# A change to a kernel

A Trainium2 kernel in raw Bass. Each change is traced through the code before it is run; then its result is given, and at the end why.

## The inputs

From the reference program:

~~~python
kernel_name = 'mk_recurrent_d1_jaxref_r8_f075e5'
~~~

The reference program's inputs, by name, type and shape:

~~~text
L0_attn_x: float32 [2, 1024, 128]
L0_attn_W_in: float32 [384, 128]
L0_attn_conv_w: float32 [192, 4]
L0_attn_conv_b: float32 [192]
L0_attn_W_gates: float32 [384, 192]
L0_attn_b_gates: float32 [384]
L0_attn_forget_base: float32 [192]
L0_attn_W_out: float32 [128, 192]
L0_ffn_Wqkv: float32 [6, 128, 3072]
L0_ffn_q_scale: float32 [6, 64]
L0_ffn_k_scale: float32 [6, 64]
L0_ffn_Wo: float32 [6, 1024, 128]
L0_ffn_ln_g: float32 [6, 128]
L0_ffn_ln_b: float32 [6, 128]
L0_ffn_W1: float32 [6, 128, 682]
L0_ffn_b1: float32 [6, 682]
L0_ffn_W2: float32 [6, 341, 128]
L0_ffn_b2: float32 [6, 128]
~~~

## The kernel

This version passes the check below. Parts that the changes do not touch are left out, as marked.

~~~python
import math
from contextlib import ExitStack
import numpy as np
import concourse.bass as bass
# ... lines 5 to 10 stand in the diff
P = 128
B, SEQ, DIM = 2, 1024, 128
TILES = SEQ // P
HIDDEN, CONV_K = 192, 4
HID_LO, HID_HI = P, HIDDEN - P
DEPTH, HEADS, DH, WINDOW = 6, 16, 64, 32
INNER = HEADS * DH
HP = HEADS // 2
# ... lines 19 to 21 left out
MASKED = -1e30
LN_EPS = 1e-5
NORM_FLOOR_SQ = 1e-24
STEPS = DEPTH * TILES
LOOP = 6
DRAIN = 5
COLS = 512
SM_G, SM_B, SM_B2, SM_VAL, SM_GATE = 0, 1, 2, 3, 6
SMALL = 9
def valid(step):
    return not isinstance(step, int) or 0 <= step < STEPS
def valid(step):
    return not isinstance(step, int) or 0 <= step < STEPS
# ... lines 35 to 66 left out
def fill(order, i, what):
# ... lines 68 to 70 left out
    full = order(LOOP)
# ... lines 72 to 75 left out
def build(nc, a):
    with ExitStack() as ctx:
        def sb(name, shape, dt=F32):
            return ctx.enter_context(nc.sbuf_tensor(name, shape, dt))
        def sem(name):
            return ctx.enter_context(nc.semaphore(name))
        x = sb("x", [P, B, 1 + SEQ])
        xmid = sb("xmid", [P, B, 1 + SEQ])
# ... lines 84 to 91 left out
def recurrent_branch(nc, a, x, branch, ident, eps_col, s_const, w):
    with ExitStack() as ctx:
        def sb(name, shape, dt=F32):
            return ctx.enter_context(nc.sbuf_tensor(name, shape, dt))
        def sem(name):
            return ctx.enter_context(nc.semaphore(name))
# ... lines 98 to 130 left out
        s_xh, s_conv, s_f, s_i, s_al, s_a2, s_be, s_g = (sem("r_xh"), sem("r_conv"), sem("r_forget"), sem("r_input"),
                                                         sem("r_alpha"), sem("r_alpha_sq"), sem("r_beta"), sem("r_gate"))
        s_dr, s_h = sem("r_drive"), sem("r_h")
        s_out = sem("r_branch")
# ... lines 135 to 141 left out
        with nc.Block() as block:
            @block.sync
            def _(sp):
# ... lines 145 to 157 left out
                sp.dma_start(w.rot[:, :, :], a["rot"]).then_inc(w.consts, 16)
                sp.dma_start(w.scales[:, :, :].rearrange("p l d -> p (l d)"), a["scales"].partition_broadcast(P)).then_inc(w.consts, 16)
                sp.dma_start(w.mask[:, :, :], a["mask"]).then_inc(w.consts, 16)
                sp.dma_start(w.first[:, :, :], a["first"]).then_inc(w.consts, 16)
                w.load_first(sp)
            @block.gpsimd
            def _(pool):
                nc.gpsimd.memset(eps_col[:, :], LN_EPS).then_inc(s_set, 1)
                nc.gpsimd.memset(one_col[:, :], 1e-6).then_inc(s_set, 1)
                nc.gpsimd.memset(xh[:, :, 0:CONV_K - 1], 0.0).then_inc(s_set, 1)
                nc.gpsimd.memset(x[:, :, 0:1], 0.0).then_inc(s_set, 1)
# ... lines 169 to 174 stand in the diff
                for t in range(NT):
                    dve.wait_ge(s_x[t // PART], 16)
                    v.bn_stats(stats[:, t, :], xt[:, t, :]).then_inc(s_st, 1)
# ... lines 178 to 181 left out
                v.tensor_scalar(ve[:, :], mv[:, :, 1], LN_EPS, None, ALU.add).then_inc(s_ve, 1)
                dve.wait_ge(s_y0, 1)
                v.tensor_tensor(nw[:, :], rstd[:, :], rstd[:, :], ALU.mult).then_inc(s_nw, 1)
                dve.wait_ge(s_nw, 1)
                v.tensor_tensor(nw[:, :], nw[:, :], ve[:, :], ALU.mult).then_inc(s_nw, 1)
                dve.wait_ge(s_nw, 2)
                v.tensor_scalar(nw[:, :], nw[:, :], -0.5, 1.5, ALU.mult, ALU.add).then_inc(s_nw, 1)
                dve.wait_ge(s_nw, 3)
                v.tensor_tensor(rstd[:, :], rstd[:, :], nw[:, :], ALU.mult).then_inc(s_nw, 1)
                dve.wait_ge(s_nw, 4)
                for t in range(NT):
                    v.tensor_scalar(xt[:, t, :], xt[:, t, :], mv[:, t, 0:1], rstd[:, t:t + 1],
                                    ALU.subtract, ALU.mult).then_inc(s_xn, 1)
# ... lines 195 to 255 left out
            def _(act):
# ... lines 257 to 291 left out
            def _(pe):
                mm = nc.tensor.matmul
# ... lines 294 to 308 left out
                def from_y(c0, b):
                    hi = slice(HID_HI * b, HID_HI * (b + 1))
                    for half in range(2):
                        cols = slice(half * COLS, (half + 1) * COLS)
# ... lines 313 to 329 left out
                for b in range(B):
                    pe.wait_ge(s_i, 3)
                    pe.wait_ge(s_h, 4 + 2 * b)
                    hi = slice(HID_HI * b, HID_HI * (b + 1))
                    for half in range(2):
                        cols = slice(half * COLS, (half + 1) * COLS)
                        mm(ps[:, 2 * b + half, :], wo_lo[:, :], gate[:, b, cols], start=True, stop=False)
                        m = mm(ps[:, 2 * b + half, :], wo_hi[hi, :], gate[hi, 2, cols], start=False, stop=True)
# ... lines 338 to 340 left out
def layer_tiles(nc, ctx, a, xmid):
    def sb(name, shape, dt=F32):
        return ctx.enter_context(nc.sbuf_tensor(name, shape, dt))
    def sem(name):
        return ctx.enter_context(nc.semaphore(name))
# ... lines 346 to 352 stand in the diff
    w.ln_gb = sb("ln_gb", [P, SM_B2])
    w.b2 = sb("b2", [P, 2])
# ... lines 355 to 362 stand in the diff
    w.v_own = per_stream("v_own", [P, INNER])
    w.v_back = per_stream("v_back", [P, INNER])
    w.qbd = sb("qbd", [P, HP, 4, 2, WINDOW])
# ... lines 366 to 377 stand in the diff
        sp.dma_start(w.ln_gb[:, :], a["small"][l, :, 0:SM_B2]).then_inc(w.gb_in, 16)
    def load_w1(sp, l):
        sp.dma_start(w.w1[:, :], a["W1"][l, :, :]).then_inc(w.w1_in, 16)
    def load_b1(sp, l):
        sp.dma_start(w.b1[:, :], a["small"][l, :, SM_VAL:SMALL]).then_inc(w.w1_in, 16)
    def load_w2(sp, l):
        sp.dma_start(w.w2[:, 0:2, :], a["W2"][l, 0:2 * P, :].rearrange("(c p) n -> p c n", p=P)).then_inc(w.w2_in, 16)
        sp.dma_start(w.w2[0:FF - 2 * P, 2, :], a["W2"][l, 2 * P:FF, :]).then_inc(w.w2_in, 16)
# ... lines 386 to 399 stand in the diff
            g.memset(w.v_own[b][:, :], 0.0)
            g.memset(w.v_back[b][:, :], 0.0)
        g.memset(w.qbd[:, :, :, :, :], 0.0)
        g.memset(w.pbd[:, :, :, :, :, :], 0.0)
        g.memset(xmid[:, :, 0:1], 0.0)
        g.memset(w.ones[:, :], 1.0)
# ... lines 406 to 412 stand in the diff
        def sb(name, shape, dt=F32):
            return ctx.enter_context(nc.sbuf_tensor(name, shape, dt))
        def sem(name):
# ... lines 416 to 425 stand in the diff
        t2 = sb("t2", [P, 2 * INNER])
        qkr = per_stream("qkr", [P, 2 * INNER])
        v_new = per_stream("v_new", [P, INNER])
        pr = per_stream("pr", [P, HP, 2, 2 * WINDOW])
        rmax, rsum, rrec = (per_stream(n, [P, 2 * HP]) for n in ("rmax", "rsum", "rrec"))
        oT = sb("oT", [P, HP, 2, 2 * WINDOW])
        fx, fc, fsq, fxn, diag = (sb(n, [P, B, P]) for n in ("fx", "fc", "fsq", "fxn", "diag"))
        hid = sb("hid", [P, len(FF_CHUNKS), B, P])
        ps_qn = [ctx.enter_context(nc.psum_tensor(f"ps_qn{i}", [P, COLS], F32)) for i in range(2)]
        ps_tr = [ctx.enter_context(nc.psum_tensor(f"ps_tr{i}", [P, COLS], F32)) for i in range(2)]
        ps_s = ctx.enter_context(nc.psum_tensor("ps_s", [P, HP, 2, 2 * WINDOW], F32))
# ... lines 437 to 451 stand in the diff
        s_full, s_read = sem("scores_filled"), sem("scores_read")
        max_ready, shifted, exp_ready, sum_ready, rec_ready, probs_ready = map(streams, (
            "max_ready", "shifted", "exp_ready", "sum_ready", "rec_ready", "probs_ready"))
        fx_ready, diag_ready, fxn_ready, gel_ready = map(sem, (
            "fx_ready", "diag_ready", "fxn_ready", "gelu_ready"))
        NEWTON = 11
        def layer_of(step):
            return step // TILES
        def cols(step, lead):
# ... lines 461 to 466 stand in the diff
        def wait_fill(eng, sems, order, i, what):
            if exists(order, i, what):
                bank, n = fill(order, i, what)
                eng.wait_ge(sems[bank], n)
        def ring_free(eng, done, bank, count):
# ... lines 472 to 486 stand in the diff
                def move_v(i, b):
                    j = i - 1
                    if not valid(j):
                        return
                    if isinstance(j, int) and j == 0:
                        sp.wait_ge(cleared, 1)
                    else:
                        wait_fill(sp, pv_full, pv_order, i, ("pv", b, 1))
                    sp.dma_start(v_back[b][0:WINDOW, :], v_own[b][P - WINDOW:P, :]).then_inc(v_carried[b], 16)
                    wait_fill(sp, qn_done, qn_order, j, ("qkv", b, 5))
                    sp.dma_start(v_back[b][WINDOW:P, :], v_new[b][0:P - WINDOW, :]).then_inc(v_moved[b], 16)
                    sp.wait_ge(v_carried[b], (j + 1) * 16)
                    sp.dma_start(v_own[b][:, :], v_new[b][:, :]).then_inc(v_moved[b], 16)
                def load_next_wqkv(l):
                    i = l * TILES + TILES - 1
                    wait_fill(sp, qn_full, qn_order, i, ("qkv", 1, 1))
# ... lines 503 to 510 stand in the diff
                    again = 0 < l < DEPTH
                    for b in range(B):
# ... lines 513 to 525 left out
                    if again:
                        wait_fill(sp, qn_full, qn_order, i + 3, ("up", 2))
# ... lines 528 to 548 left out
                    else:
                        move_v(i + TILES - 1, 1)
            @block.tensor
            def _(pe):
                mm, tr = nc.tensor.matmul, nc.tensor.transpose
                def flat(t):
                    return t[:, :, :].rearrange("p b t -> p (b t)")
                def next_bank(i, what):
                    bank, n = fill(qn_order, i, what)
                    ring_free(pe, qn_done, bank, n)
                    return bank
                def qkv(i, b, chunks):
                    if not valid(i):
# ... lines 562 to 572 stand in the diff
                        return
                    pe.wait_ge(probs_ready[b], j + 1)
                    for f in range(2):
                        bank, n = fill(tr_order, i, ("probs", b, f))
                        ring_free(pe, tr_done, bank, n)
                        for m in range(4):
                            last = tr(ps_tr[bank][:, m * P:(m + 1) * P],
                                      pr[b][:, 4 * f + m, :, :].rearrange("p u k -> p (u k)"), ident[:, :])
                        last.then_inc(tr_full[bank], 1)
                def transpose_qk(i, b, k):
# ... lines 583 to 586 left out
                    for f in (2 * k, 2 * k + 1):
                        bank, n = fill(tr_order, i, ("qk", b, f))
                        ring_free(pe, tr_done, bank, n)
                        for m in range(4):
                            last = tr(ps_tr[bank][:, m * P:(m + 1) * P], qkr[b][:, (4 * f + m) * P:(4 * f + m + 1) * P],
                                      ident[:, :])
                        last.then_inc(tr_full[bank], 1)
                def scores(i, b):
# ... lines 595 to 599 left out
                    if b:
                        pe.wait_ge(s_read, 2 * j + 1)
                    else:
                        wait_prev(pe, s_read, 2 * j, j)
                    for hp in range(HP):
                        for u in range(2):
                            for odd in range(2):
                                w = 2 * u + odd
                                last = mm(ps_s[64 * odd:64 * odd + 64, hp, u, :],
# ... lines 609 to 611 left out
                def probs_v(i, b):
# ... lines 613 to 617 left out
                    for f in range(2):
# ... lines 619 to 621 left out
                        for m in range(8):
                            hp, odd = 4 * f + m // 2, m % 2
                            v = (v_own if odd else v_back)[b]
                            for h in range(2):
                                head = 2 * hp + h
                                last = mm(ps_pv[bank][DH * h:DH * (h + 1), m * DH:(m + 1) * DH], v[:, head * DH:(head + 1) * DH],
                                          pbd[:, hp, odd, h, :, :].rearrange("p u q -> p (u q)"), start=True, stop=True)
                        last.then_inc(pv_full[bank], 1)
                def out_projection(i, b):
# ... lines 631 to 635 left out
                    if valid(j):
# ... lines 637 to 639 left out
                        for hp in range(HP):
                            last = mm(ps_pv[bank][:, 0:P], wo[:, hp, :], oT[:, hp, :, :].rearrange("p a c -> p (a c)"),
                                      start=(hp == 0), stop=(hp == HP - 1))
                    if b == 0 and valid(m):
                        pe.wait_ge(w2_in, (layer_of(m) + 1) * 32)
                        wait_fill(pe, qn_done, qn_order, i - 1, ("up", 2))
                        for c, (r, w) in enumerate(FF_CHUNKS):
                            last = mm(ps_pv[bank][:, DOWN], w2[0:w, c, :], hid[0:w, c, :, :].rearrange("p b t -> p (b t)"),
                                      start=(c == 0), stop=(c == len(FF_CHUNKS) - 1))
                    if b == 0 and valid(n):
                        wait_fill(pe, qn_done, qn_order, i, "centre")
                        for s in range(B):
                            last = mm(ps_pv[bank][:, VAR + s:VAR + s + 1], fsq[:, s, :], mean_col[:, :], start=True, stop=True)
                    if b == 0 or not valid(n):
                        last.then_inc(pv_full[bank], 1)
                def ffn_broadcast(i):
# ... lines 656 to 660 left out
                    mm(ps_pv[bank][:, DOWN], ones[:, :], flat(diag), start=True, stop=True).then_inc(pv_full[bank], 1)
                def ffn_centre(i):
# ... lines 663 to 665 left out
                    pe.wait_ge(fx_ready, n + 1)
                    bank = next_bank(i, "centre")
                    mm(ps_qn[bank][:, 0:B * P], centre_w[:, :], flat(fx), start=True, stop=True).then_inc(qn_full[bank], 1)
                def ffn_up(i, c):
# ... lines 670 to 672 left out
                    if c == 0:
                        pe.wait_ge(w1_in, (layer_of(m) + 1) * 32)
                        pe.wait_ge(fxn_ready, m + 1)
                    r, w = FF_CHUNKS[c]
                    bank = next_bank(i, ("up", c))
# ... lines 678 to 684 stand in the diff
                    if b == 0:
                        ffn_centre(i)
                    qkv(i, b, (2, 3))
                    out_projection(i, b)
                    transpose_qk(i, b, 0)
                    if b == 0:
                        qkv(i, b, (4,))
                    else:
                        ffn_up(i, 0)
                    transpose_qk(i, b, 1)
                    if b == 0:
                        qkv(i, b, (5,))
                    else:
                        ffn_up(i, 1)
                    scores(i, b)
                    if b == 1:
                        qkv(i, b, (4, 5))
                        ffn_up(i, 2)
                        ffn_broadcast(i)
                pe.wait_ge(cleared, 1)
                pe.wait_ge(centre_ready, 1)
                steps(pe, half)
            @block.scalar
            def _(act):
# ... lines 709 to 711 left out
                def evac_probs(i, b):
# ... lines 713 to 717 left out
                    for k in range(2):
                        bank, n = fill(tr_order, i, ("probs", b, k))
                        act.wait_ge(tr_full[bank], n)
                        for u in range(2):
                            rows = slice(DH * u, DH * (u + 1))
                            last = f(pbd[rows, 4 * k:4 * k + 4, :, :, u, :].rearrange("p m a h q -> p (m a h) q"),
# ... lines 724 to 753 left out
                def evac_qk(i, b):
# ... lines 755 to 761 left out
                    for k in range(2):
                        bank, n = fill(tr_order, i, ("qk", b, k))
                        act.wait_ge(tr_full[bank], n)
                        for h in range(2):
                            rows = slice(DH * h, DH * (h + 1))
                            last = f(qbd[rows, 4 * k:4 * k + 4, :, h, :],
                                     ps_tr[bank][rows, :].rearrange("p (m w q) -> p m w q", m=4, w=4), ACT.Copy)
                        last.then_inc(tr_done[bank], 1)
                    act.wait_ge(k_carried[b], j + 1)
                    for k in range(2):
                        bank, n = fill(tr_order, i, ("qk", b, 2 + k))
                        act.wait_ge(tr_full[bank], n)
                        f(kT[b][:, 4 * k:4 * k + 4, WINDOW:],
                          ps_tr[bank][:, :].rearrange("p (m t) -> p m t", m=4), ACT.Copy).then_inc(tr_done[bank], 1)
# ... lines 776 to 780 left out
                def ffn_square(i):
# ... lines 782 to 785 left out
                    act.wait_ge(qn_full[bank], k)
# ... lines 787 to 791 left out
                    f(fsq[:, :, :].rearrange("p b t -> p (b t)"), ps_qn[bank][:, 0:B * P], ACT.Square).then_inc(qn_done[bank], 1)
                def ffn_gelu(i, c):
# ... lines 794 to 797 left out
                    act.wait_ge(qn_full[bank], k)
                    if c == 0 and not (isinstance(m, int) and m == 0):
                        wait_fill(act, pv_full, pv_order, i, ("out", 0))
# ... lines 801 to 807 stand in the diff
                    if b == 0:
                        ffn_square(i)
                    evac_qkv(i, b, (2, 3))
                    if b == 0:
# ... lines 812 to 817 stand in the diff
                        ffn_gelu(i, 1)
# ... lines 819 to 824 stand in the diff
            def _(dve):
                v = nc.vector
                def shift_in(i, b):
                    if not valid(i):
# ... lines 829 to 836 stand in the diff
                    for c in (2, 3):
                        wait_fill(dve, qn_done, qn_order, s, ("qkv", b, c))
                    wait_prev(dve, newton[b], NEWTON * s, s)
                    v.tensor_reduce(ss[b][:, 0:2 * HEADS], sq[b][:, :].rearrange("p (h d) -> p h d", d=DH),
                                    AX.X, ALU.add).then_inc(ss_sum[b], 1)
                def floor(s, b):
                    if not valid(s):
                        return
                    dve.wait_ge(ss_sum[b], s + 1)
                    v.tensor_scalar(ss[b][:, 0:2 * HEADS], ss[b][:, 0:2 * HEADS], NORM_FLOOR_SQ, None,
                                    ALU.max).then_inc(ss_ready[b], 1)
                def sine(s, b, k):
# ... lines 849 to 855 left out
                    for c in (2 * k, 2 * k + 1):
                        wait_fill(dve, qn_done, qn_order, s, ("qkv", b, c))
                    part = slice(k * INNER, (k + 1) * INNER)
                    swapped = qk[b][:, part].rearrange("p (h s d) -> p h s d", s=2, d=DH // 2)[:, :, ::-1, :]
                    v.tensor_tensor(t2[:, part].rearrange("p (h s d) -> p h s d", s=2, d=DH // 2), swapped,
                                    tab[:, 2 * k + 1:2 * k + 2, :].rearrange("p o (s d) -> p o s d", s=2)
                                    .broadcast_to([P, HEADS, 2, DH // 2]), ALU.mult).then_inc(rotated[b], 1)
                def cosine(s, b, k):
# ... lines 864 to 867 left out
                    v.tensor_tensor(src, src, tab[:, 2 * k:2 * k + 1, :].broadcast_to([P, HEADS, DH]),
                                    ALU.mult).then_inc(rotated[b], 1)
                def inverse_root(s, b, n, k):
                    lo = 0 if valid(s) else 2 * HEADS
                    hi = 2 * HEADS + B if b == 0 and valid(n) else 2 * HEADS
# ... lines 873 to 875 left out
                    if k > 0:
                        dve.wait_ge(newton[b], NEWTON * s + k)
                    if k == 0:
                        if valid(s):
                            dve.wait_ge(ss_ready[b], s + 1)
# ... lines 881 to 885 left out
                    elif k == 1:
                        ins = v.tensor_scalar(y.bitcast(I32), y.bitcast(I32), -1.0, float(0x5f3759df), ALU.mult, ALU.add)
                    elif k % 3 == 2:
                        ins = v.tensor_tensor(t, y, y, ALU.mult)
                    elif k % 3 == 0:
                        ins = v.scalar_tensor_tensor(t, t, -0.5, w, ALU.mult, ALU.mult)
                    else:
                        ins = v.scalar_tensor_tensor(y, t, 1.5, y, ALU.add, ALU.mult)
                    ins.then_inc(newton[b], 1)
                def carry_k(i, b):
                    j = i - 1
                    if not valid(j):
# ... lines 898 to 904 stand in the diff
                    dve.wait_ge(s_full, 2 * j + b + 1)
# ... lines 906 to 912 stand in the diff
                    dve.wait_ge(s_read, 2 * j + b + 1)
                    v.tensor_reduce(rmax[b][:, :], pr[b][:, :, :, :].rearrange("p m u k -> p (m u) k"), AX.X,
                                    ALU.max).then_inc(max_ready[b], 1)
                def row_sums(j, b):
# ... lines 917 to 919 left out
                    v.tensor_reduce(rsum[b][:, :], pr[b][:, :, :, :].rearrange("p m u k -> p (m u) k"), AX.X,
                                    ALU.add).then_inc(sum_ready[b], 1)
# ... lines 922 to 931 left out
                def take_out0(i):
# ... lines 933 to 937 left out
                    if valid(n):
                        if not (isinstance(n, int) and n == 0):
                            dve.wait_ge(newton[0], NEWTON * i)
                        last = v.tensor_scalar(ss[0][:, 2 * HEADS:], ps_pv[bank][:, VAR:VAR + B], LN_EPS, None, ALU.add)
                    if valid(j):
                        last = residual(bank, j, 0)
                    if valid(m):
                        dve.wait_ge(b2_in, (layer_of(m) + 1) * 16)
                        last = v.scalar_tensor_tensor(x[:, :, cols(m, 1)],
                                                      ps_pv[bank][:, DOWN].rearrange("p (b t) -> p b t", b=B),
                                                      b2[:, 0:1], xmid[:, :, cols(m, 1)], ALU.add, ALU.add)
                    last.then_inc(pv_done[bank], 1)
                def take_out1(i):
# ... lines 951 to 955 left out
                    if valid(j):
                        last = residual(bank, j, 1)
                    if valid(m):
                        wait_fill(dve, qn_full, qn_order, i - 1, ("up", 2))
                        last = v.tensor_tensor(fxn[:, :, :].rearrange("p b t -> p (b t)"),
                                               fc[:, :, :].rearrange("p b t -> p (b t)"), ps_pv[bank][:, DOWN], ALU.mult)
                    last.then_inc(pv_done[bank], 1)
                    if valid(m):
                        dve.wait_ge(pv_done[bank], k)
                        dve.wait_ge(gb_in, (layer_of(m) + 1) * 16)
                        v.tensor_scalar(fxn[:, :, :], fxn[:, :, :], ln_gb[:, SM_G:SM_G + 1], ln_gb[:, SM_B:SM_B + 1],
                                        ALU.mult, ALU.add).then_inc(fxn_ready, 1)
                def ffn_shift(i):
                    n = i - 3
                    if not valid(n):
                        return
                    for b in range(B):
# ... lines 973 to 980 stand in the diff
                        return
                    dve.wait_ge(newton[0], NEWTON * (i + 1))
                    if not (isinstance(n, int) and n == 0):
                        wait_fill(dve, pv_full, pv_order, i - 1, ("out", 1))
                    for s in range(B):
                        last = v.tensor_scalar(diag[:, s, :], ident[:, :], rinv[0][:, 2 * HEADS + s:2 * HEADS + s + 1], None,
                                               ALU.mult)
                    last.then_inc(diag_ready, 1)
                def ffn_gate(i, c):
# ... lines 990 to 992 left out
                    w = FF_CHUNKS[c][1]
                    bank, k = fill(qn_order, i, ("up", c))
                    dve.wait_ge(gel_ready, 3 * m + c + 1)
# ... lines 996 to 1002 stand in the diff
                    s, j = i - 1, i - 2
                    take_out1(i)
                    carry_k(i, 0)
                    masked(j, 1)
                    ffn_shift(i)
                    maxima(j, 1)
                    sine(s, 1, 0)
                    square_sums(s, 1)
                    cosine(s, 1, 0)
# ... lines 1012 to 1025 stand in the diff
                    s, j = i, i - 1
                    take_out0(i)
                    carry_k(i, 1)
                    masked(j, 0)
                    maxima(j, 0)
                    sine(s, 0, 0)
                    square_sums(s, 0)
                    cosine(s, 0, 0)
                    floor(s, 0)
                    sine(s, 0, 1)
                    root(0)
                    row_sums(j, 0)
                    root(1)
# ... lines 1039 to 1059 stand in the diff
            def _(pool):
                g = nc.gpsimd
                def tables(i):
# ... lines 1063 to 1065 left out
                    g.tensor_tensor(tab[:, :, :].rearrange("p k d -> p (k d)").unsqueeze(1),
                                    rot[:, at(i), :], scales[:, bass.ds(layer_of(i), 1), :],
                                    ALU.mult).then_inc(tab_ready, 1)
                def add(s, b, k):
# ... lines 1070 to 1074 left out
                    part = slice(k * INNER, (k + 1) * INNER)
                    g.tensor_tensor(qkr[b][:, part], qk[b][:, part], t2[:, part], ALU.add).then_inc(added[b], 1)
                def scale(s, b, k):
                    if not valid(s):
                        return
                    if k == 0:
                        pool.wait_ge(newton[b], NEWTON * (s + 1))
                    pool.wait_ge(added[b], 2 * s + k + 1)
                    part = qkr[b][:, k * INNER:(k + 1) * INNER].rearrange("p (h d) -> p h d", d=DH)
                    g.tensor_tensor(part, part, rinv[b][:, k * HEADS:(k + 1) * HEADS].unsqueeze(2)
                                    .broadcast_to([P, HEADS, DH]), ALU.mult).then_inc(qk_ready[b], 1)
                def less_max(j, b):
# ... lines 1087 to 1089 left out
                    rows = pr[b][:, :, :, :].rearrange("p m u k -> p (m u) k")
                    g.tensor_tensor(rows, rows, rmax[b][:, :].unsqueeze(2).broadcast_to([P, 2 * HP, 2 * WINDOW]),
                                    ALU.subtract).then_inc(shifted[b], 1)
                def scale_probs(j, b):
                    if not valid(j):
                        return
                    pool.wait_ge(rec_ready[b], j + 1)
# ... lines 1097 to 1103 stand in the diff
                    less_max(j, other)
                    add(s, other, 0)
                    scale_probs(j, other)
                    add(s, other, 1)
                    scale(s, other, 0)
                    scale(s, other, 1)
                pool.wait_ge(consts, 64)
                steps(pool, half)
def combine(nc, a, x, branch, ident):
    with ExitStack() as ctx:
        def sem(name):
            return ctx.enter_context(nc.semaphore(name))
# ... lines 1116 to 1120 left out
        xin_in, sig_ready, silu_ready, prod_ready, tr_full, sum_ready, out_sent = map(sem, (
            "c_input", "c_sigmoid", "c_silu", "c_product", "c_transposed", "c_sum", "c_out"))
        QUARTERS = 4
        def quarter(t, q, lead=0):
            return t[:, q // 2, lead + (q % 2) * COLS:lead + (q % 2 + 1) * COLS]
        with nc.Block() as block:
            @block.sync
            def _(sp):
# ... lines 1129 to 1137 left out
            def _(act):
# ... lines 1139 to 1141 left out
            def _(dve):
                v = nc.vector
                def add_input(q):
                    dve.wait_ge(xin_in, 16 * QUARTERS)
                    dve.wait_ge(tr_full, q + 1)
                    v.tensor_tensor(out[:, 4 * q:4 * q + 4, :].rearrange("p t d -> p (t d)"), ps[:, q, :],
                                    xin[:, 4 * q:4 * q + 4, :].rearrange("p t d -> p (t d)"), ALU.add).then_inc(sum_ready, 1)
                for q in range(QUARTERS):
                    dve.wait_ge(sig_ready, q + 1)
                    v.tensor_tensor(quarter(sig, q), quarter(sig, q), quarter(x, q, 1), ALU.mult).then_inc(silu_ready, 1)
                    dve.wait_ge(silu_ready, q + 1)
                    v.tensor_tensor(quarter(sig, q), quarter(sig, q), quarter(branch, q), ALU.mult).then_inc(prod_ready, 1)
# ... lines 1154 to 1157 left out
            def _(pe):
# ... lines 1159 to 1165 left out
def rotary_constants():
    f = np.float32
    half = np.arange(0, DH, 2, dtype=f)
    inv_freq = (f(1.0) / np.power(f(10000.0), half / f(DH))).astype(f)
    t = np.arange(SEQ, dtype=f)
    freqs = (t[:, None] * inv_freq[None, :]).astype(f)
    base = ((half + f(0.4 * DH)) / f(1.4 * DH)).astype(f)
    power = ((t - f(SEQ // 2)) / f(WINDOW // 2)).astype(f)
    scale = np.power(base[None, :], power[:, None]).astype(f)
    cos, sin, inv = np.cos(freqs), np.sin(freqs), (f(1.0) / scale)
    parts = []
    for s in (scale, inv):
        c, n = cos * s, sin * s
        parts += [c, c, -n, n]
# ... lines 1180 to 1195 stand in the diff
    import concourse.bacc as bacc
    from concourse.bass_utils import run_bass_kernel_spmd
    def arr(v):
        return np.ascontiguousarray(v)
    by_channel = np.stack([*np.asarray(L0_attn_conv_w).T, np.asarray(L0_attn_conv_b),
                           *np.asarray(L0_attn_b_gates).reshape(2, HIDDEN), np.asarray(L0_attn_forget_base)], 1)
    rec_par = np.stack([by_channel[0:HID_LO], np.concatenate([by_channel[HID_LO:], by_channel[HID_LO:]])], 1)
    qs, ks = np.asarray(L0_ffn_q_scale), np.asarray(L0_ffn_k_scale)
    swap = np.r_[DH // 2:DH, 0:DH // 2]
    scales = np.concatenate([qs, qs[:, swap], ks, ks[:, swap]], 1).reshape(-1)
    small = np.zeros((DEPTH, P, SMALL), np.float32)
    small[:, :, SM_G], small[:, :, SM_B], small[:, :, SM_B2] = np.asarray(L0_ffn_ln_g), np.asarray(L0_ffn_ln_b), np.asarray(L0_ffn_b2)
    b1 = np.asarray(L0_ffn_b1)
# ... lines 1209 to 1215 stand in the diff
        "w_out_t": arr(np.asarray(L0_attn_W_out).T), "rec_par": arr(rec_par), "Wqkv": arr(L0_ffn_Wqkv), "Wo": arr(L0_ffn_Wo),
        "W1": arr(L0_ffn_W1), "W2": arr(L0_ffn_W2), "scales": arr(scales), "small": small,
        "rot": rotary_constants(), "mask": mask_constants(), "first": first, "ident": np.eye(P, dtype=np.float32),
# ... lines 1219 to 1225 left out
~~~

## The check

Each version is built for the chip and then run in the instruction-level simulator with its race detector on. The run must end, and the outputs must be finite and agree with the reference within bounds. A version can fail by a data race, a semaphore race, a deadlock, NaN or inf, wrong values, a read of memory that it has not written, or a refusal by the build. The simulator fills memory that was never written with NaN and refuses most reads of bytes that still belong to an earlier tile.

## Change 1, to the kernel above

~~~diff
--- before.py
+++ after.py
@@ -5,6 +5,7 @@
 from concourse import mybir
 F32 = mybir.dt.float32
 I32 = mybir.dt.int32
+F32R = mybir.dt.float32r
 ALU = mybir.AluOpType
 ACT = mybir.ActivationFunctionType
 AX = mybir.AxisListType
@@ -169,6 +170,9 @@
                 w.clear(nc.gpsimd)
                 pool.wait_ge(s_const, 16)
                 nc.gpsimd.tensor_scalar(w.centre_w[:, :], ident[:, :], -1.0 / DIM, None, ALU.add).then_inc(w.centre_ready, 1)
+                for part in range(3):
+                    w.split_high(nc.gpsimd.tensor_copy, pool, 0, part)
+                    w.split_low(nc.gpsimd, pool, 0, part)
             @block.vector
             def _(dve):
                 v = nc.vector
@@ -346,7 +350,8 @@
     def per_stream(name, shape):
         return [sb(f"{name}{b}", shape) for b in range(B)]
     w = LayerTiles()
-    w.wqkv = sb("wqkv", [P, 3 * INNER])
+    w.w_raw = sb("w_raw", [P, INNER])
+    w.w_hi, w.w_lo = sb("w_hi", [P, 3 * INNER], F32R), sb("w_lo", [P, 3 * INNER], F32R)
     w.wo = sb("wo", [P, HP, DIM])
     w.w1 = sb("w1", [P, 2 * FF])
     w.w2 = sb("w2", [P, len(FF_CHUNKS), DIM])
@@ -355,8 +360,8 @@
     w.b1 = sb("b1", [P, SMALL - SM_VAL])
     w.rot = sb("rot", [P, TILES, 4 * DH])
     w.scales = sb("scales", [P, DEPTH, 4 * DH])
-    w.mask = sb("mask", [P, TILES, P])
-    w.first = sb("first", [P, TILES, WINDOW])
+    w.mask = sb("mask", [P, 2, P])
+    w.first = sb("first", [P, 2, WINDOW])
     w.centre_w = sb("centre_w", [P, P])
     w.mean_col = sb("mean_col", [P, 1])
     w.ones = sb("ones", [P, P])
@@ -366,12 +371,20 @@
     w.kT = per_stream("kT", [P, HP, WINDOW + P])
     w.pbd = sb("pbd", [P, HP, 2, 2, 2, WINDOW])
     w.consts, w.cleared, w.centre_ready = sem("consts_loaded"), sem("cleared"), sem("centre_w_ready")
-    w.wqkv_in = [sem(f"w{n}_loaded") for n in "qkv"]
+    w.wqkv_in, w.hi_ready, w.lo_ready = [[sem(f"w{n}_{what}") for n in "qkv"] for what in ("loaded", "high", "low")]
     w.wo_in, w.gb_in, w.w1_in, w.w2_in, w.b2_in = map(sem, (
         "wo_loaded", "ln_gb_loaded", "w1_loaded", "w2_loaded", "b2_loaded"))
     def load_wqkv(sp, l, part):
         c = slice(part * INNER, (part + 1) * INNER)
-        sp.dma_start(w.wqkv[:, c], a["Wqkv"][l, :, c]).then_inc(w.wqkv_in[part], 16)
+        sp.dma_start(w.w_raw[:, :], a["Wqkv"][l, :, c]).then_inc(w.wqkv_in[part], 16)
+    def split_high(copy, eng, l, part):
+        c = slice(part * INNER, (part + 1) * INNER)
+        eng.wait_ge(w.wqkv_in[part], (l + 1) * 16)
+        copy(w.w_hi[:, c], w.w_raw[:, :]).then_inc(w.hi_ready[part], 1)
+    def split_low(e, eng, l, part):
+        c = slice(part * INNER, (part + 1) * INNER)
+        eng.wait_ge(w.hi_ready[part], l + 1)
+        e.tensor_tensor(w.w_lo[:, c], w.w_raw[:, :], w.w_hi[:, c].bitcast(F32), ALU.subtract).then_inc(w.lo_ready[part], 1)
     def load_wo(sp, l):
         sp.dma_start(w.wo[:, :, :], a["Wo"][l, :, :].rearrange("(c p) n -> p c n", p=P)).then_inc(w.wo_in, 16)
     def load_gb(sp, l):
@@ -386,14 +399,16 @@
     def load_b2(sp, l):
         sp.dma_start(w.b2[:, :], a["small"][l, :, SM_B2:SM_B2 + 2]).then_inc(w.b2_in, 16)
     def load_first(sp):
-        for part in range(3):
-            load_wqkv(sp, 0, part)
+        load_wqkv(sp, 0, 0)
         load_wo(sp, 0)
         load_gb(sp, 0)
         load_w1(sp, 0)
         load_b1(sp, 0)
         load_w2(sp, 0)
         load_b2(sp, 0)
+        for part in (1, 2):
+            sp.wait_ge(w.lo_ready[part - 1], 1)
+            load_wqkv(sp, 0, part)
     def clear(g):
         for b in range(B):
             g.memset(w.kT[b][:, :, :], 0.0)
@@ -406,7 +421,7 @@
         g.memset(w.mean_col[:, :], 1.0 / DIM).then_inc(w.cleared, 1)
     w.load_wqkv, w.load_wo, w.load_gb, w.load_w1, w.load_b1, w.load_w2, w.load_b2 = (
         load_wqkv, load_wo, load_gb, load_w1, load_b1, load_w2, load_b2)
-    w.load_first, w.clear = load_first, clear
+    w.load_first, w.clear, w.split_high, w.split_low = load_first, clear, split_high, split_low
     return w
 def layers(nc, a, x, xmid, ident, w):
     with ExitStack() as ctx:
@@ -416,10 +431,10 @@
             return ctx.enter_context(nc.semaphore(name))
         def per_stream(name, shape):
             return [sb(f"{name}{b}", shape) for b in range(B)]
-        wqkv, wo, w1, w2, ln_gb, b2, b1, rot, scales, mask, first, centre_w, mean_col, ones, v_own, v_back, qbd, kT, pbd = (
-            w.wqkv, w.wo, w.w1, w.w2, w.ln_gb, w.b2, w.b1, w.rot, w.scales, w.mask, w.first, w.centre_w, w.mean_col, w.ones, w.v_own, w.v_back, w.qbd, w.kT, w.pbd)
+        w_hi, w_lo, wo, w1, w2, ln_gb, b2, b1, rot, scales, mask, first, centre_w, mean_col, ones, v_own, v_back, qbd, kT, pbd = (
+            w.w_hi, w.w_lo, w.wo, w.w1, w.w2, w.ln_gb, w.b2, w.b1, w.rot, w.scales, w.mask, w.first, w.centre_w, w.mean_col, w.ones, w.v_own, w.v_back, w.qbd, w.kT, w.pbd)
         tab = sb("tab", [P, 4, DH])
-        xs = per_stream("xs", [P, P])
+        xs_hi, xs_lo = ([sb(f"xs_{n}{b}", [P, P], F32R) for b in range(B)] for n in ("hi", "lo"))
         qk = per_stream("qk", [P, 2 * INNER])
         sq = per_stream("sq", [P, 2 * INNER])
         ss, rinv, newt = (per_stream(n, [P, 2 * HEADS + B]) for n in ("ss", "rinv", "newt"))
@@ -437,15 +452,15 @@
         ps_pv = [ctx.enter_context(nc.psum_tensor(f"ps_pv{i}", [P, COLS], F32)) for i in range(2)]
         DOWN = slice(P, P + B * P)
         VAR = P + B * P
-        consts, cleared, centre_ready, wqkv_in, wo_in, gb_in, w1_in, w2_in, b2_in = (
-            w.consts, w.cleared, w.centre_ready, w.wqkv_in, w.wo_in, w.gb_in, w.w1_in, w.w2_in, w.b2_in)
+        consts, cleared, centre_ready, lo_ready, wo_in, gb_in, w1_in, w2_in, b2_in = (
+            w.consts, w.cleared, w.centre_ready, w.lo_ready, w.wo_in, w.gb_in, w.w1_in, w.w2_in, w.b2_in)
         qn_full, qn_done = [[sem(f"qn_{n}{i}") for i in range(2)] for n in ("filled", "evacuated")]
         tr_full, tr_done = [[sem(f"tr_{n}{i}") for i in range(2)] for n in ("filled", "evacuated")]
         pv_full, pv_done = [[sem(f"pv_{n}{i}") for i in range(2)] for n in ("filled", "evacuated")]
         def streams(name):
             return [sem(f"{name}{b}") for b in range(B)]
         tab_ready = sem("tab_ready")
-        xs_ready, ss_sum, ss_ready, newton = map(streams, ("xs_ready", "ss_sum", "ss_ready", "newton"))
+        xs_high, xs_ready, ss_sum, ss_ready, newton = map(streams, ("xs_high", "xs_ready", "ss_sum", "ss_ready", "newton"))
         rotated, added, qk_ready = map(streams, ("rotated", "added", "qk_ready"))
         v_carried, v_moved = map(streams, ("v_carried", "v_moved"))
         k_carried = streams("k_carried")
@@ -461,6 +476,8 @@
             return bass.ds((step % TILES) * P + lead, P)
         def at(step):
             return bass.ds(step % TILES, 1)
+        def later(step):
+            return bass.ds((step % TILES + TILES - 1) // TILES, 1)
         def wait_prev(eng, semaphore, value, step):
             if not (isinstance(step, int) and step == 0):
                 eng.wait_ge(semaphore, value)
@@ -472,15 +489,25 @@
             if not (isinstance(count, int) and count == 1):
                 eng.wait_ge(done[bank], count - 1)
         def steps(eng, half):
-            for i in range(LOOP):
-                half(i, 0)
-                half(i, 1)
-            with eng.Fori(LOOP, STEPS) as i:
-                half(i, 0)
-                half(i, 1)
+            def change(i):
+                half(i, 0, None)
+                half(i, 1, layer_of(i + 1))
+                half(i + 1, 0, layer_of(i + 1))
+                half(i + 1, 1, None)
+            def plain(i):
+                half(i, 0, None)
+                half(i, 1, None)
+            for i in range(TILES - 1):
+                plain(i)
+            change(TILES - 1)
+            with eng.Fori(TILES + 1, STEPS - TILES, TILES) as i0:
+                with eng.Fori(i0, i0 + TILES - 2) as i:
+                    plain(i)
+                change(i0 + TILES - 2)
+            with eng.Fori(STEPS - TILES + 1, STEPS) as i:
+                plain(i)
             for i in range(STEPS, STEPS + DRAIN):
-                half(i, 0)
-                half(i, 1)
+                plain(i)
         with nc.Block() as block:
             @block.sync
             def _(sp):
@@ -503,8 +530,10 @@
                     w.load_wqkv(sp, l + 1, 0)
                     move_v(i, 1)
                     wait_fill(sp, qn_full, qn_order, i, ("qkv", 1, 3))
+                    sp.wait_ge(lo_ready[0], l + 2)
                     w.load_wqkv(sp, l + 1, 1)
                     wait_fill(sp, qn_full, qn_order, i, ("qkv", 1, 5))
+                    sp.wait_ge(lo_ready[1], l + 2)
                     w.load_wqkv(sp, l + 1, 2)
                 for l in range(DEPTH + 1):
                     i = l * TILES
@@ -562,11 +591,13 @@
                         return
                     if 0 in chunks:
                         pe.wait_ge(xs_ready[b], i + 1)
-                    pe.wait_ge(wqkv_in[chunks[0] // 2], (layer_of(i) + 1) * 16)
+                    pe.wait_ge(lo_ready[chunks[0] // 2], layer_of(i) + 1)
                     for c in chunks:
                         bank = next_bank(i, ("qkv", b, c))
-                        mm(ps_qn[bank][:, :], xs[b][:, :], wqkv[:, c * COLS:(c + 1) * COLS],
-                           start=True, stop=True).then_inc(qn_full[bank], 1)
+                        part = slice(c * COLS, (c + 1) * COLS)
+                        mm(ps_qn[bank][:, :], xs_hi[b][:, :], w_hi[:, part], start=True, stop=False)
+                        mm(ps_qn[bank][:, :], xs_hi[b][:, :], w_lo[:, part], start=False, stop=False)
+                        mm(ps_qn[bank][:, :], xs_lo[b][:, :], w_hi[:, part], start=False, stop=True).then_inc(qn_full[bank], 1)
                 def transpose_probs(i, b):
                     j = i - 2
                     if not valid(j):
@@ -678,7 +709,7 @@
                     mm(ps_qn[bank][0:w, 0:B * P], w1[:, r:r + w], flat(fxn), start=True, stop=True)
                     mm(ps_qn[bank][0:w, B * P:2 * B * P], w1[:, FF + r:FF + r + w], flat(fxn),
                        start=True, stop=True).then_inc(qn_full[bank], 1)
-                def half(i, b):
+                def half(i, b, change):
                     transpose_probs(i, b)
                     qkv(i, b, (0, 1))
                     probs_v(i, b)
@@ -801,7 +832,7 @@
                     w = FF_CHUNKS[c][1]
                     f(hid[0:w, c, :, :].rearrange("p b t -> p (b t)"), ps_qn[bank][0:w, B * P:2 * B * P], ACT.Gelu,
                       bias=b1[0:w, len(FF_CHUNKS) + c:len(FF_CHUNKS) + c + 1], scale=1.0).then_inc(gel_ready, 1)
-                def half(i, b):
+                def half(i, b, change):
                     evac_probs(i, b)
                     evac_qkv(i, b, (0, 1))
                     evac_pv(i, b)
@@ -812,6 +843,10 @@
                         exps(i - 2, 1)
                     else:
                         exps(i - 1, 0)
+                    if b == 1 and change is not None:
+                        w.split_high(round_weights, act, change, 0)
+                    if b == 0 and change is not None:
+                        w.split_high(round_weights, act, change, 2)
                     evac_qk(i, b)
                     if b == 1:
                         ffn_gelu(i, 0)
@@ -819,6 +854,10 @@
                     evac_qkv(i, b, (4, 5))
                     if b == 1:
                         ffn_gelu(i, 2)
+                    if b == 1 and change is not None:
+                        w.split_high(round_weights, act, change, 1)
+                def round_weights(out, weights):
+                    return f(out, weights, ACT.Copy)
                 act.wait_ge(cleared, 1)
                 steps(act, half)
             @block.vector
@@ -829,8 +868,16 @@
                         return
                     if not (isinstance(i, int) and i == 0):
                         wait_fill(dve, qn_full, qn_order, i - 1, ("qkv", b, 5))
-                    v.tensor_copy(xs[b][0:64, :], x[0:64, b, cols(i, 1)])
-                    v.tensor_copy(xs[b][64:P, :], x[64:P, b, cols(i, 0)]).then_inc(xs_ready[b], 1)
+                    v.tensor_scalar(xs_hi[b][0:64, :], x[0:64, b, cols(i, 1)], 1.0, None, ALU.mult)
+                    v.tensor_scalar(xs_hi[b][64:P, :], x[64:P, b, cols(i, 0)], 1.0, None, ALU.mult).then_inc(xs_high[b], 1)
+                def shift_in_low(i, b):
+                    if not valid(i):
+                        return
+                    dve.wait_ge(xs_high[b], i + 1)
+                    for rows, lead in ((slice(0, 64), 1), (slice(64, P), 0)):
+                        last = v.tensor_tensor(xs_lo[b][rows, :], x[rows, b, cols(i, lead)], xs_hi[b][rows, :].bitcast(F32),
+                                               ALU.subtract)
+                    last.then_inc(xs_ready[b], 1)
                 def square_sums(s, b):
                     if not valid(s):
                         return
@@ -898,7 +945,7 @@
                         return
                     wait_prev(dve, s_full, 2 * j + b - 1, j)
                     v.tensor_tensor(kT[b][:, :, 0:WINDOW], kT[b][:, :, P:P + WINDOW],
-                                    first[:, at(j), :].broadcast_to([P, HP, WINDOW]), ALU.mult).then_inc(k_carried[b], 1)
+                                    first[:, later(j), :].broadcast_to([P, HP, WINDOW]), ALU.mult).then_inc(k_carried[b], 1)
                 def masked(j, b):
                     if not valid(j):
                         return
@@ -906,7 +953,7 @@
                     wait_fill(dve, tr_full, tr_order, j + 1, ("probs", b, 1))
                     flat = pr[b][:, :, :, :].rearrange("p m u k -> p m (u k)")
                     v.tensor_tensor(flat, ps_s[:, :, :, :].rearrange("p m u k -> p m (u k)"),
-                                    mask[:, at(j), :].broadcast_to([P, HP, P]), ALU.add).then_inc(s_read, 1)
+                                    mask[:, later(j), :].broadcast_to([P, HP, P]), ALU.add).then_inc(s_read, 1)
                 def maxima(j, b):
                     if not valid(j):
                         return
@@ -973,8 +1020,8 @@
                         wait_fill(dve, pv_done, pv_order, i - 1, ("out", b))
                     if not (isinstance(n, int) and n == 0):
                         wait_fill(dve, qn_full, qn_order, i - 1, "centre")
-                    v.tensor_copy(fx[0:64, :, :], xmid[0:64, :, cols(n, 1)])
-                    v.tensor_copy(fx[64:P, :, :], xmid[64:P, :, cols(n, 0)]).then_inc(fx_ready, 1)
+                    v.tensor_scalar(fx[0:64, :, :], xmid[0:64, :, cols(n, 1)], 1.0, None, ALU.mult)
+                    v.tensor_scalar(fx[64:P, :, :], xmid[64:P, :, cols(n, 0)], 1.0, None, ALU.mult).then_inc(fx_ready, 1)
                 def ffn_diag(i):
                     n = i - 3
                     if not valid(n):
@@ -996,7 +1043,7 @@
                     gel = hid[0:w, c, :, :].rearrange("p b t -> p (b t)")
                     v.scalar_tensor_tensor(gel, ps_qn[bank][0:w, 0:B * P], b1[0:w, c:c + 1], gel,
                                            ALU.add, ALU.mult).then_inc(qn_done[bank], 1)
-                def half0(i):
+                def half0(i, change):
                     def root(*ks):
                         for k in ks:
                             inverse_root(i - 1, 1, None, k)
@@ -1012,14 +1059,18 @@
                     floor(s, 1)
                     sine(s, 1, 1)
                     root(0)
+                    if change is not None:
+                        w.split_low(v, dve, change, 2)
                     row_sums(j, 1)
                     root(1)
                     row_recips(j, 1)
                     root(2)
                     cosine(s, 1, 1)
                     shift_in(i, 1)
-                    root(*range(3, NEWTON))
-                def half1(i):
+                    root(3, 4)
+                    shift_in_low(i, 1)
+                    root(*range(5, NEWTON))
+                def half1(i, change):
                     def root(*ks):
                         for k in ks:
                             inverse_root(i, 0, i - 3, k)
@@ -1039,21 +1090,27 @@
                     row_recips(j, 0)
                     root(2)
                     cosine(s, 0, 1)
+                    if change is not None:
+                        w.split_low(v, dve, change, 0)
                     shift_in(i + 1, 0)
                     root(3)
                     ffn_gate(i, 0)
                     root(4)
                     ffn_gate(i, 1)
+                    shift_in_low(i + 1, 0)
                     root(*range(5, NEWTON))
                     ffn_diag(i)
                     ffn_gate(i, 2)
-                def half(i, b):
+                    if change is not None:
+                        w.split_low(v, dve, change, 1)
+                def half(i, b, change):
                     if b:
-                        half1(i)
+                        half1(i, change)
                     else:
-                        half0(i)
+                        half0(i, change)
                 dve.wait_ge(consts, 64)
                 shift_in(0, 0)
+                shift_in_low(0, 0)
                 steps(dve, half)
                 wait_fill(dve, pv_done, pv_order, STEPS + DRAIN - 1, ("out", 0))
             @block.gpsimd
@@ -1097,7 +1154,7 @@
                     rows = pr[b][:, :, :, :].rearrange("p m u k -> p (m u) k")
                     g.tensor_tensor(rows, rows, rrec[b][:, :].unsqueeze(2).broadcast_to([P, 2 * HP, 2 * WINDOW]),
                                     ALU.mult).then_inc(probs_ready[b], 1)
-                def half(i, b):
+                def half(i, b, change):
                     s, j, other = (i, i - 1, 0) if b else (i - 1, i - 2, 1)
                     if b:
                         tables(i)
@@ -1180,16 +1237,16 @@
     tab = np.concatenate(parts, 1).astype(f)
     return np.ascontiguousarray(tab.reshape(TILES, P, 4 * DH).transpose(1, 0, 2))
 def mask_constants():
-    m = np.full((2, 2, WINDOW, TILES, 2, 2 * WINDOW), MASKED, np.float32)
+    m = np.full((2, 2, WINDOW, 2, 2, 2 * WINDOW), MASKED, np.float32)
     q = np.arange(WINDOW)[:, None]
     k = np.arange(2 * WINDOW)[None, :]
     ok = (k >= q) & (k <= q + WINDOW)
     for par in range(2):
-        for t in range(TILES):
+        for t in range(2):
             for u in range(2):
                 valid = ok & ((k >= WINDOW) if t == 0 and u == 0 and par == 0 else True)
                 m[par, :, :, t, u, :] = np.where(valid, 0.0, MASKED)
-    return m.reshape(P, TILES, P)
+    return m.reshape(P, 2, P)
 def kernel(L0_attn_x, L0_attn_W_in, L0_attn_conv_w, L0_attn_conv_b, L0_attn_W_gates, L0_attn_b_gates,
            L0_attn_forget_base, L0_attn_W_out, L0_ffn_Wqkv, L0_ffn_q_scale, L0_ffn_k_scale, L0_ffn_Wo, L0_ffn_ln_g,
            L0_ffn_ln_b, L0_ffn_W1, L0_ffn_b1, L0_ffn_W2, L0_ffn_b2):
@@ -1209,7 +1266,7 @@
     for c, (r, m) in enumerate(FF_CHUNKS):
         small[:, 0:m, SM_VAL + c] = b1[:, r:r + m]
         small[:, 0:m, SM_GATE + c] = b1[:, FF + r:FF + r + m]
-    first = np.ones((P, TILES, WINDOW), np.float32)
+    first = np.ones((P, 2, WINDOW), np.float32)
     first[:, 0, :] = 0.0
     arrays = {
         "x": arr(L0_attn_x), "w_in_t": arr(np.asarray(L0_attn_W_in).T), "w_gates_t": arr(np.asarray(L0_attn_W_gates).T),
~~~

### Trace

1. Hunks in order.
- The `F32R` alias is added.
- Pool in the recurrent block gets `split_high`/`split_low` for three parts.
- `wqkv` becomes `w_raw` [P,1024] plus `w_hi`, `w_lo` [P,3072] F32R. `mask` and `first` shrink from 8 slots to 2.
- Semaphores `hi_ready` and `lo_ready` are added. `load_wqkv` targets `w_raw`.
- `load_first` loads part 0 early and parts 1 and 2 after `lo_ready`.
- `xs` becomes `xs_hi`, `xs_lo`; `xs_high` is added; `later` is added.
- `steps` is rebuilt with `change`/`plain` and nested loops.
- SP gets two `lo_ready` waits.
- `qkv` issues three matmuls per bank.
- ACT and DVE get splits at a layer change. `shift_in` gains a low half, and `fx` copies become multiplies.
- The mask and first constants on the host shrink.

2. Loop coverage. Static steps are 0..6, then `change(7)` runs 7 and 8. `Fori(TILES + 1, STEPS - TILES, TILES)` gives i0 = 9, 17, 25, 33. For i0=9 the inner loop runs 9..14 and `change(15)` runs 15, 16. For i0=33 it runs 33..38 and then 39, 40. The tail is 41..47, and the drain is 48..52. Every step occurs once, in order, on each engine. Changes fall at 7, 15, 23, 31, 39 with layers 1..5, which are the five reloads. The body of `fill` is partly left out; static steps 6..8 now pass integers to it, as the drain already does with larger ones. Whether `Fori` takes a register as its lower bound is not printed.

3. Indices. `later`: step%8 = 0 gives 7//8 = 0; 1 gives 1; 7 gives 14//8 = 1. The old constants differed only for `t == 0`, and `first[:, 0, :] = 0.0`. So two slots hold the same information, and the host shapes [P,2,P] and [P,2,WINDOW] match the tiles and their DMAs.

4. Start-up. SP loads part 0, and Pool waits `wqkv_in[0]` 16, writes `w_hi`, increments `hi_ready[0]`; `split_low` waits 1 and increments `lo_ready[0]`. SP waits `lo_ready[part - 1]` 1 before part 1 overwrites `w_raw`. Could Pool sit behind something SP has yet to send? Its only earlier wait in the printed tail is `s_const` 16; its producer is not printed. All SP loads that precede the new waits are issued without needing Pool's split. Pool reads across partitions nowhere: each core reads its own rows, and the high-to-low step has a semaphore.

5. Does the part 0 reload at step 7 trample old data? The last reader of `w_raw` for layer 0 is Pool's part 2 subtraction; PE waited on `lo_ready[2]` 1 in step 0, before the `("qkv", 1, 1)` fill that SP waits on. Part 0 of `w_hi` and `w_lo` was last read by that fill's matmuls. The Trainium skill's TensorE page says matmuls complete in program order, so the increment on the third covers all three. ACT then waits for the DMA at 32, and DVE waits for `hi_ready[0]` 2. The chain is closed.

6. Part 1: SP waits `("qkv", 1, 3)` and `lo_ready[0]` >= 2. Since `split_low` waited on the high half, both readers of `w_raw` are finished. Part 2: SP waits `("qkv", 1, 5)` and `lo_ready[1]` >= 2. Then PE at step 8 waits `lo_ready[c]` >= 2 for each part, which also covers ACT's write through DVE's wait. At step 15 the part 0 reload follows `("qkv", 1, 1)` of step 15, and PE had waited `lo_ready[2]` 2 at step 8, so the middle trip matches. The same holds at 39 with value 6.

7. Is there a cycle at step 7? ACT in half(7,1) stops at `split_high` part 0 after `evac_qkv` (2,3) and `exps`. SP needs only `qkv(7,1,(0,1))`. DVE reaches `split_low` 0 after `masked`, `maxima`, `row_sums`, which need ACT work before the split. ACT continues with `evac_qk`, gelu and (4,5), then stops at part 1. SP's `move_v(7,1)` in between waits the step 7 `pv` fill, which PE makes early, and step 6's `qn_done`. DVE finishes `ffn_gate(7,2)` from gelu 2, which precedes ACT's part 1 split, and only then waits `hi_ready[1]`. No cycle.

8. Step 8, b=0. ACT waits for part 2 after `exps(6,1)`; SP needs `lo_ready[1]`, raised at the end of DVE half1(7). DVE half0(8) up to `root(0)` needs `s_full` of `scores(7,1)`, already issued by PE. PE stops at `qkv(8,0,(4,))`; before it come only the first `transpose_qk` pair, whose banks were freed by `evac_probs`, earlier than ACT's split. `row_sums` comes after `split_low` 2, but ACT's `exps` do not need it. SP's `move_v(8,0)` follows the part 2 load, and nothing the load needs waits on it. The suspicion ends without a cycle.

9. `xs` pair. `shift_in` waits the previous step's `("qkv", b, 5)` fill, whose increment is on the `xs_lo` matmul, so both tiles are free. `shift_in_low` waits `xs_high` i+1 before reading, as the VectorE page's stale-read warning requires. PE waits `xs_ready`, raised by the low half only, in the same half-step order as before. `x` at tile i is rewritten by DVE itself several steps later. Step 48's extra symbolic shift waits 49 and meets 49.

10. Legality. Both matmul operands are F32R, 512 columns, one bank, one group with `start` on the first only. Rows start at 0 and 64 on every input of a subtraction, the same quadrant. Pool touches SBUF only. Engines write F32R outputs from fp32, so rounding happens at the write; the low part carries the remainder, and the dropped low-by-low term is tiny.

11. Space. Growth is 16384 (weights) + 1024 (`xs`) − 3072 − 768 = 13568 B per partition. For the layers phase: x and `xmid` 16400; `branch`, taken as [P,2,1024], 8192; `ident` 512. Layer tiles come to about 96.8 KB with FF at its maximum of 384, and the tiles inside `layers` to 89088 plus about 1.2 KB. That is about 212264 B against about 208 KiB (224 − 16 KiB); a smaller FF leaves more. It fits, narrowly. The recurrent branch's tiles are left out, so its peak cannot be formed.

12. Weighing. No unordered access, cycle or unwritten read appears. The riskiest new access is the reuse of the single `w_raw`, closed by `sp.wait_ge(lo_ready[0], l + 2)` and its part 1 twin. What remains is the narrow space margin and the nested loop bound, neither shown to fail. The forecast is a pass.

Verdict before the run: it passes the check (chance of passing: 80 in 100).

### Result

The version passed the check.

## Why change 1 passed

A near version deadlocked:

~~~text
DeadlockException: Deadlock detected!
simulate(): machine quiescent with 20 timeline(s) still parked — deadlock:
  core 0 I-10648: parked on SemWait { wait: SyncWait { sync_type: semaphore, id: 168, ant_name: Some("newton1"), wait_mode: sem_ge_imm, wait_value: Some(88), wait_reg: None }, receive_overhead_ns: 8 }
  core 0 I-3447: parked on SemWait { wait: SyncWait { sync_type: semaphore, id: 112, ant_name: Some("wv_low"), wait_mode: sem_ge_imm, wait_value: Some(2), wait_reg: None }, receive_overhead_ns: 12 }
[cut]
~~~

From that version to this one:

~~~diff
--- before.py
+++ after.py
@@ -846,7 +846,7 @@
                     if b == 1 and change is not None:
                         w.split_high(round_weights, act, change, 0)
-                    evac_qk(i, b)
                     if b == 0 and change is not None:
                         w.split_high(round_weights, act, change, 2)
+                    evac_qk(i, b)
                     if b == 1:
                         ffn_gelu(i, 0)
@@ -1060,4 +1060,6 @@
                     sine(s, 1, 1)
                     root(0)
+                    if change is not None:
+                        w.split_low(v, dve, change, 2)
                     row_sums(j, 1)
                     root(1)
@@ -1065,6 +1067,4 @@
                     root(2)
                     cosine(s, 1, 1)
-                    if change is not None:
-                        w.split_low(v, dve, change, 2)
                     shift_in(i, 1)
                     root(3, 4)
~~~

The weakest place is the change of the value weights at step 8, b=0. PE runs `transpose_qk(i, b, 0)`, then `qkv(i, b, (4,))`, then `transpose_qk(i, b, 1)`. The `qkv` call waits `lo_ready[2]` (`wv_low`) for 2, so the second pair of transposes cannot start before the new weights are split.

ACT's `evac_qk` needs that second pair: its last loop waits for fills `("qk", b, 2 + k)`. In this version ACT runs `w.split_high(round_weights, act, change, 2)` before `evac_qk(i, b)`. DVE's `split_low` then gets its high half, `wv_low` reaches 2 and PE goes on.

In the near version `evac_qk(i, b)` stood first. ACT waited for transposes behind PE's `qkv`, PE waited for `wv_low`, DVE waited for `hi_ready[2]`, and that increment sat on ACT behind `evac_qk`: a closed ring. The diff's other hunk moves DVE's `split_low` ahead of `row_sums`; DVE waits for `hi_ready[2]` in either place, so that move alone would not open the ring. The message prints `wv_low` at 2, likely PE. The wait for `newton1` at 88 = 11 × 8 is likely Pool's `scale(7, 1, 0)`, starved because DVE is held in half0(8).

The deciding rule comes from the code and the message: an engine's queue stops at an unmet wait, so an increment must not stand behind a wait that depends on it. The near version's ring would hang a chip too (not run).

The trace in hindsight. Step 8 decided it: it places ACT's part 2 split after `exps(6,1)` and names "the first `transpose_qk` pair" ahead of PE's stop. Its "only" there is false: `transpose_probs`, the chunks 0 to 3 of `qkv`, `probs_v`, `ffn_centre` and `out_projection` also stand ahead of it, without changing the outcome. It leaves unsaid that `evac_qk` must follow the split because its second pair lies behind that stop.

Step 11 is false in "about 96.8 KB" and "212264 B": at FF 384 the layer tiles add to 97068 B and the total to about 212460 B, still under about 208 KiB. Step 6 is inexact in "The same holds at 39 with value 6": the part 0 reload at 39 rests on PE's wait for `lo_ready[2]` at 5 in step 32, while 6 is the value of the later SP waits and of PE's waits at step 40.

The result settles the register-bounded inner `Fori`, the `fill` calls, and the unformed peak of the recurrent branch. Step 2 rested on left-out lines of `fill`, step 8 on those of `scores`, and step 11 on a guess at the shape of `branch`.

To carry over. When work is added to an engine's queue to feed a matmul, list the waits ahead of it on that queue, and check that none needs a later instruction of the engine that the new work unblocks.
